# A change to a kernel

A Trainium2 kernel in raw Bass. Each change is traced through the code before it is run; then its result is given, and at the end why.

## The inputs

The reference program's inputs, by name, type and shape:

~~~text
x: float32 [8, 512, 256]
cond_1024: float32 [8, 256]
L0_cond_Wx: float32 [256, 1024]
L0_cond_Wh: float32 [256, 1024]
L0_cond_b: float32 [1024]
L1_cond_w_W: float32 [512, 512]
L1_cond_w_b: float32 [512]
L1_cond_wx_W: float32 [256, 256]
L1_cond_wx_b: float32 [256]
L1_cond_wh_W: float32 [256, 256]
L1_cond_wh_b: float32 [256]
~~~

## The kernel

This version passes the check below.

~~~python
import concourse.bass as bass
from concourse import mybir
from contextlib import ExitStack
def recurrent_layers(nc, x, state0, wx0, wh0, wx1, wh1, biases, out):
    F32 = mybir.dt.float32
    F16 = mybir.dt.float16
    ALU = mybir.AluOpType
    ACT = mybir.ActivationFunctionType
    AX = mybir.AxisListType
    P = 128
    STEPS = 512
    B = 8
    K = 2
    S = K * B
    PART = 2
    SP = K * PART * B
    CH = 4
    CHUNK = CH * S
    BODY = 2 * CH
    LAG = BODY
    M0, M1 = 8, 6
    G, I, F, O = [6, 7], [0, 1], [2, 3], [4, 5]
    HID, OUT, CAND, MEM = [0, 1], [2, 3], [4, 5], [4, 5]
    VS = 64.0
    WS = 64.0
    ACC = VS * WS
    ctx = ExitStack()
    with ctx:
        def sb(name, shape, dt=F32):
            return ctx.enter_context(nc.sbuf_tensor(name, shape, dt))
        def sem(name):
            return ctx.enter_context(nc.semaphore(name))
        xs = sb("xs", [P, STEPS * S])
        stage = sb("stage", [P, 2 * K * (M0 + M1) * P])
        WCOLS = {"wx0": M0 * P, "wh0": M0 * P, "wx1": M1 * P, "wh1": M1 * P}
        wparts = {n: sb(n + "_parts", [P, PART, K, c], F16) for n, c in WCOLS.items()}
        NB, LOW = M0 + M1 + K, 32
        bias = sb("bias", [2 * LOW, P])
        bias_rows = sb("bias_rows", [2 * LOW, P], F16)
        full = sb("full", [2 * LOW, NB, CH, B], F16)
        chosen = sb("chosen", [2 * LOW, NB, CH, B], F16)
        cond = sb("cond", [P, S])
        x_parts = sb("x_parts", [P, 2, CH, K, PART, B], F16)
        x1_parts = sb("x1_parts", [P, 2, CH, K, PART, B], F16)
        h0_parts = sb("h0_parts", [P, K, PART, B], F16)
        h1_parts = sb("h1_parts", [P, K, PART, B], F16)
        h0_all = sb("h0_all", [P, BODY, S])
        h1_all = sb("h1_all", [P, BODY, S, 2])
        z_g = sb("z_g", [P, S])
        z_i = sb("z_i", [P, S])
        z_f = sb("z_f", [P, S])
        z_o = sb("z_o", [P, S])
        g_new = sb("g_new", [P, S])
        i_gate = sb("i_gate", [P, S])
        o_gate = sb("o_gate", [P, S])
        cell_pairs = [sb(f"cell_pairs{i}", [P, 2 * S + 2]) for i in range(2)]
        f_pairs = sb("f_pairs", [P, 2 * S])
        t_cell = sb("t_cell", [P, S])
        z_hid = sb("z_hid", [P, S])
        z_out = sb("z_out", [P, S])
        mem_pairs = sb("mem_pairs", [P, 2, CH, S, 2])
        hid_pairs = sb("hid_pairs", [P, 2 * S])
        mem = sb("mem", [P, 2 * S])
        out_pairs = sb("out_pairs", [P, 2 * S])
        mix_pairs = sb("mix_pairs", [P, 2 * S])
        def bank(name):
            return ctx.enter_context(nc.psum_tensor(name, [P, 512], F32))
        WIDTH = CH * PART * B
        b_i = [bank(f"b_i_mem{i}") for i in range(2)]
        b_f = [bank(f"b_f_cand{i}") for i in range(2)]
        b_g = [bank(f"b_g_hid{i}") for i in range(2)]
        b_o = [bank(f"b_o_out{i}") for i in range(2)]
        BANKS = [b_i, b_f, b_g, b_o]
        def cols(banks, first, tiles):
            return [t[:, first * WIDTH:(first + tiles) * WIDTH]
                    .rearrange("p (t m q b) -> p t m q b", t=CH, m=tiles, q=PART) for t in banks]
        s_i, s_mem = cols(b_i, 0, K), cols(b_i, K, K)
        s_f, s_cand = cols(b_f, 0, K), cols(b_f, K, K)
        s_g, s_hid = cols(b_g, 0, K), cols(b_g, K, K)
        s_o, s_out = cols(b_o, 0, K), cols(b_o, K, K)
        dma_x0, dma_x, dma_small = sem("dma_x0"), sem("dma_x"), sem("dma_small")
        dma_w = {n: sem("dma_" + n) for n in WCOLS}
        out_stored = sem("out_stored")
        rows_zero, full_set, chosen_ready = sem("rows_zero"), sem("full_set"), sem("chosen_ready")
        hi_ready, lo_ready = sem("hi_ready"), sem("lo_ready")
        factors_zero = sem("factors_zero")
        bias_split, bias_ready = sem("bias_split"), sem("bias_ready")
        state_hi, state_ready = sem("state_hi"), sem("state_ready")
        h0_ready, h0_whole = sem("h0_ready"), sem("h0_whole")
        g_summed, i_summed, f_summed, o_summed = sem("g_summed"), sem("i_summed"), sem("f_summed"), sem("o_summed")
        z_g_ready, z_i_ready, z_f_ready, z_o_ready = sem("z_g_ready"), sem("z_i_ready"), sem("z_f_ready"), sem("z_o_ready")
        gi_ready, cell_tanh = sem("gi_ready"), sem("cell_tanh")
        cell_terms, cell_ready = sem("cell_terms"), sem("cell_ready")
        h1_ready, h1_whole, h1_high = sem("h1_ready"), sem("h1_whole"), sem("h1_high")
        hid_summed, cand_summed, out_summed = sem("hid_summed"), sem("cand_summed"), sem("out_summed")
        z_hid_ready, z_out_ready = sem("z_hid_ready"), sem("z_out_ready")
        mem_terms = sem("mem_terms")
        mem_tanh = sem("mem_tanh")
        mix_terms = sem("mix_terms")
        mem_ready = sem("mem_ready")
        x_hi, x_split, x_used = sem("x_hi"), sem("x_split"), sem("x_used")
        x1_ready, x1_hi, x1_split, x1_used = sem("x1_ready"), sem("x1_hi"), sem("x1_split"), sem("x1_used")
        mem_summed, out_ready = sem("mem_summed"), sem("out_ready")
        STAGE_AT, at = {}, 0
        for n, c in WCOLS.items():
            STAGE_AT[n] = at
            at += K * c
        def staged(n):
            return stage[:, STAGE_AT[n]:STAGE_AT[n] + K * WCOLS[n]].rearrange("p (k c) -> p k c", k=K)
        SPLITS = [("wx0", 0, 4 * K * P), ("wh0", 0, 4 * K * P), ("wx1", 0, 3 * K * P), ("wh1", 0, 3 * K * P)]
        DONE = {n: 1 + max(i for i, s in enumerate(SPLITS) if s[0] == n) for n in WCOLS}
        FIRST = 16
        block = ctx.enter_context(nc.Block())
        LOOP_FROM, LOOP_TO = 2 * BODY, STEPS - BODY
        def slots(eng, slot, twice=False):
            for t in range(LOOP_FROM):
                slot(0, 0, t)
            with eng.Fori(LOOP_FROM // BODY, LOOP_TO // BODY, 1) as turn:
                base, base_c = eng.snap(turn * BODY), eng.snap(turn * (BODY // CH))
                more = [eng.snap(turn * (2 * BODY))] if twice else []
                for t in range(BODY):
                    slot(base, base_c, t, *more)
            for t in range(LOOP_TO, STEPS + LAG + 1):
                slot(0, 0, t)
        def when(base, t):
            return None if not isinstance(base, int) else t
        def chunk_of(c0, c):
            return xs[:, bass.ds(c0 * CHUNK + c * CHUNK, CHUNK)]
        def pair(t, par, q):
            return t[:, par].rearrange("p t k q b -> p q (t k) b")[:, q]
        def odd(t):
            return t[:, :].rearrange("p (s two) -> p s two", two=2)[:, :, 1]
        def even(t):
            return t[:, :].rearrange("p (s two) -> p s two", two=2)[:, :, 0]
        def cell_of(t):
            return cell_pairs[t % 2][:, 1:1 + 2 * S].rearrange("p (s two) -> p s two", two=2)[:, :, 0]
        @block.sync
        def _(sp):
            def rows(a, lo, hi):
                return a[:, lo:hi]
            sp.dma_start(staged("wx0"), wx0).then_inc(dma_w["wx0"], 16)
            sp.dma_start(xs[:, 0:FIRST * S], rows(x, 0, FIRST * S)).then_inc(dma_x0, 16)
            sp.dma_start(staged("wh0"), wh0).then_inc(dma_w["wh0"], 16)
            sp.dma_start(staged("wx1"), wx1).then_inc(dma_w["wx1"], 16)
            sp.dma_start(staged("wh1"), wh1).then_inc(dma_w["wh1"], 16)
            sp.dma_start(xs[:, FIRST * S:], rows(x, FIRST * S, STEPS * S)).then_inc(dma_x, 16)
            W = BODY * S
            with sp.Fori(0, STEPS // BODY, 1) as n:
                sp.wait_ge(out_ready, n * 2 + 2)
                sp.dma_start(out[:, bass.ds(n * W, W)], xs[:, bass.ds(n * W, W)]).then_inc(out_stored, 16)
            sp.wait_ge(out_stored, 16 * (STEPS // BODY))
        @block.gpsimd
        def _(pool):
            pool.dma_start(cond[:, :], state0).then_inc(dma_small, 16)
            for at in (0, LOW):
                pool.dma_start(bias[at:at + NB, :], biases).then_inc(dma_small, 16)
            pool.memset(bias_rows[:, :], 0.0).then_inc(rows_zero, 1)
            pool.memset(f_pairs[:, :], 0.0)
            pool.memset(out_pairs[:, :], 0.0)
            pool.memset(hid_pairs[:, :], 0.0).then_inc(factors_zero, 1)
            pool.memset(full[:, :, :, :], VS).then_inc(full_set, 1)
            pool.wait_ge(full_set, 1)
            for at in (0, LOW):
                pool.affine_select(out=chosen[at:at + LOW], in_=full[at:at + LOW], compare_op=ALU.is_equal, fill=0.0,
                                   base=0, pattern=[[-1, NB], [0, CH], [0, B]], channel_multiplier=1).then_inc(chosen_ready, 1)
        @block.scalar
        def _(act):
            def x_high(c, b4):
                act.activation(pair(x_parts, c % 2, 0), chunk_of(b4, c).rearrange("p (a b) -> p a b", b=B),
                               ACT.Copy, scale=VS).then_inc(x_hi, 1)
            act.wait_ge(dma_x0, 16)
            for c in range(2):
                x_high(c, 0)
            for n, lo, hi in SPLITS:
                act.wait_ge(dma_w[n], 16)
                act.activation(wparts[n][:, 0, :, lo:hi], staged(n)[:, :, lo:hi], ACT.Copy, scale=WS).then_inc(hi_ready, 1)
            act.wait_ge(factors_zero, 1)
            def tanh(out_, in_, scale=1 / ACC):
                return act.activation(out_, in_, ACT.Tanh, scale=scale)
            def sigmoid(out_, in_):
                return act.activation(out_, in_, ACT.Sigmoid, scale=1 / ACC)
            def slot(base, b4, t):
                n = when(base, t)
                u = t - LAG
                c, tt = t // CH, t % CH
                l0 = n is None or n < STEPS
                l1 = n is None or LAG <= n < STEPS + LAG
                if l0:
                    act.wait_ge(z_g_ready, base + t + 1)
                    tanh(g_new[:, :], z_g[:, :])
                    act.wait_ge(z_i_ready, base + t + 1)
                    sigmoid(i_gate[:, :], z_i[:, :]).then_inc(gi_ready, 1)
                    act.wait_ge(z_f_ready, base + t + 1)
                    sigmoid(odd(f_pairs), z_f[:, :]).then_inc(cell_terms, 1)
                    act.wait_ge(z_o_ready, base + t + 1)
                    sigmoid(o_gate[:, :], z_o[:, :])
                    act.wait_ge(cell_ready, base + t + 1)
                    tanh(t_cell[:, :], cell_of(t + 1), 1.0).then_inc(cell_tanh, 1)
                if l1:
                    act.wait_ge(z_hid_ready, base + u + 1)
                    sigmoid(odd(hid_pairs), z_hid[:, :]).then_inc(mem_terms, 1)
                if l1:
                    act.wait_ge(mem_ready, base + u + 1)
                    tanh(odd(mix_pairs), odd(mem)).then_inc(mem_tanh, 1)
                    act.wait_ge(z_out_ready, base + u + 1)
                    sigmoid(odd(out_pairs), z_out[:, :]).then_inc(mix_terms, 1)
                if tt == 1 and (n is None or c + 2 < STEPS // CH):
                    act.wait_ge(x_used, b4 + c + 1)
                    x_high(c + 2, b4)
                if tt == 0 and (n is None or 1 <= c <= STEPS // CH):
                    if n is None or c > 2:
                        act.wait_ge(x1_used, b4 + c - 2)
                    act.wait_ge(x1_ready, b4 + c)
                    act.activation(pair(x1_parts, (c - 1) % 2, 0), chunk_of(b4, c - 1).rearrange("p (a b) -> p a b", b=B),
                                   ACT.Copy, scale=VS).then_inc(x1_hi, 1)
            slots(act, slot)
        @block.vector
        def _(dve):
            V = nc.vector
            def parts(t, q):
                return t.rearrange("p k q b -> p q k b")[:, q]
            def add_parts(z, sums, done):
                V.tensor_reduce(z.rearrange("p (m b) -> p m b", b=B), sums.rearrange("p m q b -> p m b q"),
                                AX.X, ALU.add).then_inc(done, 1)
            def heads(t):
                return t.rearrange("p (k b) -> p k b", k=K)
            def pairs_of(t):
                return cell_pairs[t % 2][:, 1:1 + 2 * S].rearrange("p (s two) -> p s two", two=2)
            def steps_of(t, c):
                first = (c % 2) * CH
                return t[:, first:first + CH, :].rearrange("p t s -> p (t s)")
            dve.wait_ge(dma_small, 48)
            for pairs in cell_pairs:
                V.memset(pairs[:, :], 0.0)
            c3 = heads(cond[:, :])
            V.tensor_scalar_mul(parts(h0_parts, 0), c3, VS)
            V.tensor_scalar_mul(parts(h1_parts, 0), c3, VS)
            V.tensor_copy(h1_all[:, (LAG - 1) % BODY, :, 1], cond[:, :]).then_inc(state_hi, 1)
            dve.wait_ge(rows_zero, 1)
            V.tensor_scalar_mul(bias_rows[0:NB, :], bias[0:NB, :], WS)
            V.tensor_scalar_mul(bias_rows[LOW:LOW + NB, :], bias[LOW:LOW + NB, :], WS).then_inc(bias_split, 1)
            dve.wait_ge(state_hi, 1)
            for h in (h0_parts, h1_parts):
                V.scalar_tensor_tensor(out=parts(h, 1), in0=c3, scalar=VS, in1=parts(h, 0),
                                       op0=ALU.mult, op1=ALU.subtract).then_inc(state_ready, 1)
            dve.wait_ge(bias_split, 1)
            V.scalar_tensor_tensor(out=bias_rows[LOW:LOW + NB, :], in0=bias[LOW:LOW + NB, :], scalar=WS,
                                   in1=bias_rows[LOW:LOW + NB, :], op0=ALU.mult, op1=ALU.subtract).then_inc(bias_ready, 1)
            def low(i):
                n, lo, hi = SPLITS[i]
                dve.wait_ge(hi_ready, i + 1)
                for k in range(K):
                    ins = V.scalar_tensor_tensor(out=wparts[n][:, 1, k, lo:hi], in0=staged(n)[:, k, lo:hi], scalar=WS,
                                                 in1=wparts[n][:, 0, k, lo:hi], op0=ALU.mult, op1=ALU.subtract)
                ins.then_inc(lo_ready, 1)
            def x_low(c, b4):
                dve.wait_ge(x_hi, b4 + c + 1)
                V.scalar_tensor_tensor(out=pair(x_parts, c % 2, 1),
                                       in0=chunk_of(b4, c).rearrange("p (a b) -> p a b", b=B), scalar=VS,
                                       in1=pair(x_parts, c % 2, 0), op0=ALU.mult, op1=ALU.subtract).then_inc(x_split, 1)
            dve.wait_ge(dma_x0, 16)
            for c in range(2):
                x_low(c, 0)
            for i in range(len(SPLITS)):
                low(i)
            dve.wait_ge(dma_x, 16)
            def slot(base, b4, t, base2=0):
                n = when(base, t)
                u = t - LAG
                i0, i1 = t % BODY, (t - 1) % BODY
                c, tt = t // CH, t % CH
                l0 = n is None or n < STEPS
                l1 = n is None or LAG <= n < STEPS + LAG
                l1_before = n is None or LAG < n <= STEPS + LAG
                more_x = n is None or c + 2 < STEPS // CH
                have_x1 = n is None or 1 <= c <= STEPS // CH
                g0, g1 = c % 2, (c - LAG // CH) % 2
                if l1_before:
                    dve.wait_ge(mix_terms, base2 + 2 * u)
                    V.tensor_tensor_scan(out=h1_all[:, i1].rearrange("p s two -> p (s two)"), data0=out_pairs[:, :],
                                         data1=mix_pairs[:, :], initial=0.0, op0=ALU.mult, op1=ALU.add).then_inc(h1_whole, 1)
                if l0:
                    dve.wait_ge(g_summed, base + t + 1)
                    add_parts(z_g[:, :], s_g[g0][:, tt], z_g_ready)
                if l1_before:
                    dve.wait_ge(h1_whole, base + u)
                    V.tensor_scalar_mul(parts(h1_parts, 0), heads(h1_all[:, i1, :, 1]), VS).then_inc(h1_high, 1)
                if l0:
                    dve.wait_ge(i_summed, base + t + 1)
                    add_parts(z_i[:, :], s_i[g0][:, tt], z_i_ready)
                if l1_before:
                    dve.wait_ge(h1_high, base + u)
                    V.scalar_tensor_tensor(out=parts(h1_parts, 1), in0=heads(h1_all[:, i1, :, 1]), scalar=VS,
                                           in1=parts(h1_parts, 0), op0=ALU.mult, op1=ALU.subtract).then_inc(h1_ready, 1)
                if l0:
                    dve.wait_ge(f_summed, base + t + 1)
                    add_parts(z_f[:, :], s_f[g0][:, tt], z_f_ready)
                here = chunk_of(b4, c - 1) if have_x1 else None
                if tt == 0 and have_x1:
                    V.tensor_tensor(here, steps_of(h0_all, c - 1), here, ALU.add).then_inc(x1_ready, 1)
                if tt == 1 and have_x1:
                    dve.wait_ge(x1_hi, b4 + c)
                    V.scalar_tensor_tensor(out=pair(x1_parts, (c - 1) % 2, 1), in0=here.rearrange("p (a b) -> p a b", b=B),
                                           scalar=VS, in1=pair(x1_parts, (c - 1) % 2, 0), op0=ALU.mult,
                                           op1=ALU.subtract).then_inc(x1_split, 1)
                if tt == 2 and more_x:
                    x_low(c + 2, b4)
                if (tt == 3 and (n is None or 3 <= c)) or (n is not None and n == STEPS + LAG):
                    result = chunk_of(b4, c - 3)
                    first = (c - 3) % 2 * CH
                    V.tensor_tensor(result, h1_all[:, first:first + CH, :, 1].rearrange("p t s -> p (t s)"), result,
                                    ALU.add).then_inc(out_ready, 1)
                if l0:
                    dve.wait_ge(gi_ready, base + t + 1)
                    V.tensor_tensor(pairs_of(t)[:, :, 1], i_gate[:, :], g_new[:, :], ALU.mult).then_inc(cell_terms, 1)
                    dve.wait_ge(o_summed, base + t + 1)
                    add_parts(z_o[:, :], s_o[g0][:, tt], z_o_ready)
                    dve.wait_ge(cell_terms, base2 + 2 * t + 2)
                    V.tensor_tensor_scan(out=cell_pairs[(t + 1) % 2][:, 0:2 * S], data0=f_pairs[:, :],
                                         data1=cell_pairs[t % 2][:, 1:1 + 2 * S], initial=0.0,
                                         op0=ALU.mult, op1=ALU.add).then_inc(cell_ready, 1)
                if l1:
                    dve.wait_ge(hid_summed, base + u + 1)
                    add_parts(z_hid[:, :], s_hid[g1][:, tt], z_hid_ready)
                    dve.wait_ge(cand_summed, base + u + 1)
                    V.tensor_reduce(mem_pairs[:, g1, tt, :, 0].rearrange("p (m b) -> p m b", b=B),
                                    s_cand[g1][:, tt].rearrange("p m q b -> p m b q"), AX.X, ALU.add).then_inc(mem_terms, 1)
                if l0:
                    dve.wait_ge(cell_tanh, base + t + 1)
                    V.scalar_tensor_tensor(out=parts(h0_parts, 0), in0=heads(o_gate[:, :]), scalar=VS,
                                           in1=heads(t_cell[:, :]), op0=ALU.mult, op1=ALU.mult)
                    V.tensor_tensor(h0_all[:, i0, :], o_gate[:, :], t_cell[:, :], ALU.mult).then_inc(h0_whole, 1)
                if l1:
                    dve.wait_ge(mem_terms, base2 + 2 * u + 2)
                    V.tensor_tensor_scan(out=mem[:, :], data0=hid_pairs[:, :],
                                         data1=mem_pairs[:, g1, tt].rearrange("p s two -> p (s two)"), initial=0.0,
                                         op0=ALU.mult, op1=ALU.add).then_inc(mem_ready, 1)
                if l0:
                    dve.wait_ge(h0_whole, base + t + 1)
                    V.scalar_tensor_tensor(out=parts(h0_parts, 1), in0=heads(h0_all[:, i0, :]), scalar=VS,
                                           in1=parts(h0_parts, 0), op0=ALU.mult, op1=ALU.subtract).then_inc(h0_ready, 1)
                if l1:
                    dve.wait_ge(out_summed, base + u + 1)
                    add_parts(z_out[:, :], s_out[g1][:, tt], z_out_ready)
                    dve.wait_ge(mem_tanh, base + u + 1)
                    V.tensor_tensor(even(mix_pairs), h1_all[:, i1, :, 1], odd(mix_pairs), ALU.subtract).then_inc(mix_terms, 1)
                if tt == 2 and have_x1:
                    dve.wait_ge(mem_summed, b4 + c)
                    V.tensor_reduce(mem_pairs[:, (c - 1) % 2, :, :, 1].rearrange("p t (m b) -> p (t m) b", b=B),
                                    s_mem[(c - 1) % 2].rearrange("p t m q b -> p (t m) b q"), AX.X, ALU.add)
            slots(dve, slot, twice=True)
        @block.tensor
        def _(pe):
            def mm(o, w, rhs, start=False):
                return nc.tensor.matmul(o, w, rhs, start=start, stop=True, skip_group_check=True)
            def tile(n, q, k, m):
                return wparts[n][:, q, k, m * P:(m + 1) * P]
            def biases_in(par):
                row = 0
                for banks in BANKS:
                    for first in (0, K):
                        o = banks[par][:, first * WIDTH:(first + K) * WIDTH] \
                            .rearrange("p (t m q b) -> p m t q b", t=CH, m=K, q=PART)[:, :, :, 0]
                        mm(o, bias_rows[:, :], chosen[:, row:row + K], first == 0)
                        row += K
            def first_layer(par):
                return [(s[par], j, m) for s, ms in ((s_g, G), (s_i, I), (s_f, F), (s_o, O)) for j, m in enumerate(ms)]
            def second_layer(par):
                return [(s[par], j, m) for s, ms in ((s_mem, MEM), (s_hid, HID), (s_out, OUT)) for j, m in enumerate(ms)]
            PER = PART * K
            def inputs(rows, matrix, values, lo, hi):
                for n in range(lo, hi):
                    sums, j, m = rows[n // PER]
                    q, k = n % PER // K, n % K
                    ins = mm(sums[:, :, j].rearrange("p t q b -> p t (q b)"), tile(matrix, q, k, m),
                             values[:, :, k].rearrange("p t q b -> p t (q b)"))
                return ins
            def recurrent(sums, tiles, matrix, h):
                for j, m in enumerate(tiles):
                    for q in range(PART):
                        for k in range(K):
                            ins = mm(sums[:, j].rearrange("p q b -> p (q b)"), tile(matrix, q, k, m),
                                     h[:, k].rearrange("p q b -> p (q b)"))
                return ins
            pe.wait_ge(chosen_ready, 2)
            pe.wait_ge(bias_ready, 1)
            biases_in(0)
            pe.wait_ge(hi_ready, DONE["wx0"])
            pe.wait_ge(lo_ready, DONE["wx0"])
            pe.wait_ge(x_split, 1)
            inputs(first_layer(0), "wx0", x_parts[:, 0], 0, M0 * PER).then_inc(x_used, 1)
            pe.wait_ge(hi_ready, len(SPLITS))
            pe.wait_ge(lo_ready, len(SPLITS))
            pe.wait_ge(state_ready, 2)
            def slot(base, b4, t):
                n = when(base, t)
                u = t - LAG
                c, tt = t // CH, t % CH
                g0, g1 = c % 2, (c - LAG // CH) % 2
                other = (c + 1) % 2
                more = n is None or c + 1 < STEPS // CH
                have_x1 = n is None or 1 <= c <= STEPS // CH
                SHARE = (M0 + M1) * PER // CH
                EARLY = 3
                def x_products(lo, hi):
                    return inputs(first_layer(other), "wx0", x_parts[:, other], lo, hi)
                def x1_products(lo, hi):
                    return inputs(second_layer(other), "wx1", x1_parts[:, other], lo, hi)
                if n is None or n < STEPS:
                    if n != 0:
                        pe.wait_ge(h0_ready, base + t)
                    recurrent(s_g[g0][:, tt], G, "wh0", h0_parts).then_inc(g_summed, 1)
                    recurrent(s_i[g0][:, tt], I, "wh0", h0_parts).then_inc(i_summed, 1)
                    recurrent(s_f[g0][:, tt], F, "wh0", h0_parts).then_inc(f_summed, 1)
                    if n is None or n > LAG:
                        pe.wait_ge(z_out_ready, base + u)
                    recurrent(s_o[g0][:, tt], O, "wh0", h0_parts).then_inc(o_summed, 1)
                if tt == 0 and more:
                    pe.wait_ge(x_split, b4 + c + 2)
                    biases_in(other)
                if tt == 1 and more:
                    x_products(SHARE - 4, SHARE - 1)
                if tt == 2 and more:
                    x_products(M0 * PER - 4, M0 * PER).then_inc(x_used, 1)
                if tt == 3 and have_x1:
                    x1_products(2 * PER + 2, 2 * PER + 4)
                if n is None or LAG <= n < STEPS + LAG:
                    if n != LAG:
                        pe.wait_ge(h1_ready, base + u)
                    else:
                        pe.wait_ge(z_g_ready, base + t + 1)
                    recurrent(s_hid[g1][:, tt], HID, "wh1", h1_parts).then_inc(hid_summed, 1)
                    if n is None or n < STEPS:
                        pe.wait_ge(z_f_ready, base + t + 1)
                    recurrent(s_cand[g1][:, tt], CAND, "wh1", h1_parts).then_inc(cand_summed, 1)
                    if n is None or n < STEPS:
                        pe.wait_ge(z_o_ready, base + t + 1)
                    recurrent(s_out[g1][:, tt], OUT, "wh1", h1_parts).then_inc(out_summed, 1)
                if tt == 0 and more:
                    x_products(0, SHARE - 4)
                elif tt == 0 and have_x1:
                    biases_in(other)
                if tt == 1 and more:
                    x_products(SHARE - 1, M0 * PER - 4)
                if tt == 2 and have_x1:
                    pe.wait_ge(x1_split, b4 + c)
                    x1_products(0, 2 * PER).then_inc(mem_summed, 1)
                    x1_products(2 * PER, 2 * PER + 2)
                if tt == 3 and have_x1:
                    x1_products(2 * PER + 4, M1 * PER).then_inc(x1_used, 1)
            slots(pe, slot)
def kernel(x, cond_1024, L0_cond_Wx, L0_cond_Wh, L0_cond_b, L1_cond_w_W, L1_cond_w_b,
           L1_cond_wx_W, L1_cond_wx_b, L1_cond_wh_W, L1_cond_wh_b):
    import numpy as np
    import concourse.bacc as bacc
    from concourse import mybir as _mybir
    from concourse.bass_utils import run_bass_kernel_spmd
    n, steps, d = x.shape
    p, k = 128, d // 128
    def matrix(w):
        w = np.asarray(w)
        return np.ascontiguousarray(w.reshape(k, p, -1).transpose(1, 0, 2))
    cut = np.asarray
    b0, b_w = cut(L0_cond_b), cut(L1_cond_w_b)
    w_W = np.asarray(L1_cond_w_W)
    arrays = {
        "x": np.ascontiguousarray(np.asarray(x).reshape(n, steps, k, p).transpose(3, 1, 2, 0)).reshape(p, -1),
        "state0": np.ascontiguousarray(np.asarray(cond_1024).reshape(n, k, p).transpose(2, 1, 0)).reshape(p, -1),
        "wx0": matrix(L0_cond_Wx), "wh0": matrix(L0_cond_Wh),
        "wx1": matrix(np.concatenate([w_W[:d], np.asarray(L1_cond_wx_W)], axis=1)),
        "wh1": matrix(np.concatenate([w_W[d:], np.asarray(L1_cond_wh_W)], axis=1)),
        "biases": np.concatenate([cut(v).reshape(-1, p) for v in (
            b0[0:d], L1_cond_wx_b, b0[d:2 * d], L1_cond_wh_b, b0[3 * d:], b_w[:d], b0[2 * d:3 * d], b_w[d:])]),
    }
    nc = bacc.Bacc("TRN2", target_bir_lowering=False, num_devices=1)
    args = [nc.dram_tensor(name, a.shape, _mybir.dt.float32, kind="ExternalInput").ap() for name, a in arrays.items()]
    out = nc.dram_tensor("out", [p, steps * k * n], _mybir.dt.float32, kind="ExternalOutput").ap()
    recurrent_layers(nc, *args, out)
    r = run_bass_kernel_spmd(nc, [arrays], core_ids=[0])
    got = np.asarray(r.results[0]["out"]).reshape(p, steps, k, n)
    return np.ascontiguousarray(got.transpose(3, 1, 2, 0)).reshape(n, steps, d)
~~~

## The check

Each version is built for the chip and then run in the instruction-level simulator with its race detector on. The run must end, and the outputs must be finite and agree with the reference within bounds. A version can fail by a data race, a semaphore race, a deadlock, NaN or inf, wrong values, a read of memory that it has not written, or a refusal by the build. The simulator fills memory that was never written with NaN and refuses most reads of bytes that still belong to an earlier tile.

## Change 1, to the kernel above

~~~diff
--- before.py
+++ after.py
@@ -305,11 +305,10 @@
                                            op1=ALU.subtract).then_inc(x1_split, 1)
                 if tt == 2 and more_x:
                     x_low(c + 2, b4)
-                if (tt == 3 and (n is None or 3 <= c)) or (n is not None and n == STEPS + LAG):
-                    result = chunk_of(b4, c - 3)
-                    first = (c - 3) % 2 * CH
-                    V.tensor_tensor(result, h1_all[:, first:first + CH, :, 1].rearrange("p t s -> p (t s)"), result,
-                                    ALU.add).then_inc(out_ready, 1)
+                if tt == 3 and have_x1:
+                    dve.wait_ge(mem_summed, b4 + c)
+                    V.tensor_reduce(mem_pairs[:, (c - 1) % 2, :, :, 1].rearrange("p t (m b) -> p (t m) b", b=B),
+                                    s_mem[(c - 1) % 2].rearrange("p t m q b -> p (t m) b q"), AX.X, ALU.add)
                 if l0:
                     dve.wait_ge(gi_ready, base + t + 1)
                     V.tensor_tensor(pairs_of(t)[:, :, 1], i_gate[:, :], g_new[:, :], ALU.mult).then_inc(cell_terms, 1)
@@ -344,10 +343,11 @@
                     add_parts(z_out[:, :], s_out[g1][:, tt], z_out_ready)
                     dve.wait_ge(mem_tanh, base + u + 1)
                     V.tensor_tensor(even(mix_pairs), h1_all[:, i1, :, 1], odd(mix_pairs), ALU.subtract).then_inc(mix_terms, 1)
-                if tt == 2 and have_x1:
-                    dve.wait_ge(mem_summed, b4 + c)
-                    V.tensor_reduce(mem_pairs[:, (c - 1) % 2, :, :, 1].rearrange("p t (m b) -> p (t m) b", b=B),
-                                    s_mem[(c - 1) % 2].rearrange("p t m q b -> p (t m) b q"), AX.X, ALU.add)
+                if (tt == 3 and (n is None or 3 <= c)) or (n is not None and n == STEPS + LAG):
+                    result = chunk_of(b4, c - 3)
+                    first = (c - 3) % 2 * CH
+                    V.tensor_tensor(result, h1_all[:, first:first + CH, :, 1].rearrange("p t s -> p (t s)"), result,
+                                    ALU.add).then_inc(out_ready, 1)
             slots(dve, slot, twice=True)
         @block.tensor
         def _(pe):
@@ -355,14 +355,12 @@
                 return nc.tensor.matmul(o, w, rhs, start=start, stop=True, skip_group_check=True)
             def tile(n, q, k, m):
                 return wparts[n][:, q, k, m * P:(m + 1) * P]
-            def biases_in(par):
-                row = 0
-                for banks in BANKS:
-                    for first in (0, K):
-                        o = banks[par][:, first * WIDTH:(first + K) * WIDTH] \
+            def biases_in(par, lo, hi):
+                for i in range(lo, hi):
+                    for j in range(2):
+                        o = BANKS[i][par][:, j * K * WIDTH:(j + 1) * K * WIDTH] \
                             .rearrange("p (t m q b) -> p m t q b", t=CH, m=K, q=PART)[:, :, :, 0]
-                        mm(o, bias_rows[:, :], chosen[:, row:row + K], first == 0)
-                        row += K
+                        mm(o, bias_rows[:, :], chosen[:, (2 * i + j) * K:(2 * i + j + 1) * K], j == 0)
             def first_layer(par):
                 return [(s[par], j, m) for s, ms in ((s_g, G), (s_i, I), (s_f, F), (s_o, O)) for j, m in enumerate(ms)]
             def second_layer(par):
@@ -384,7 +382,7 @@
                 return ins
             pe.wait_ge(chosen_ready, 2)
             pe.wait_ge(bias_ready, 1)
-            biases_in(0)
+            biases_in(0, 0, len(BANKS))
             pe.wait_ge(hi_ready, DONE["wx0"])
             pe.wait_ge(lo_ready, DONE["wx0"])
             pe.wait_ge(x_split, 1)
@@ -400,8 +398,6 @@
                 other = (c + 1) % 2
                 more = n is None or c + 1 < STEPS // CH
                 have_x1 = n is None or 1 <= c <= STEPS // CH
-                SHARE = (M0 + M1) * PER // CH
-                EARLY = 3
                 def x_products(lo, hi):
                     return inputs(first_layer(other), "wx0", x_parts[:, other], lo, hi)
                 def x1_products(lo, hi):
@@ -416,14 +412,13 @@
                         pe.wait_ge(z_out_ready, base + u)
                     recurrent(s_o[g0][:, tt], O, "wh0", h0_parts).then_inc(o_summed, 1)
                 if tt == 0 and more:
-                    pe.wait_ge(x_split, b4 + c + 2)
-                    biases_in(other)
+                    biases_in(other, 0, 1)
                 if tt == 1 and more:
-                    x_products(SHARE - 4, SHARE - 1)
+                    x_products(9, 12)
                 if tt == 2 and more:
-                    x_products(M0 * PER - 4, M0 * PER).then_inc(x_used, 1)
+                    x_products(24, 27)
                 if tt == 3 and have_x1:
-                    x1_products(2 * PER + 2, 2 * PER + 4)
+                    x1_products(10, 13)
                 if n is None or LAG <= n < STEPS + LAG:
                     if n != LAG:
                         pe.wait_ge(h1_ready, base + u)
@@ -436,18 +431,21 @@
                     if n is None or n < STEPS:
                         pe.wait_ge(z_o_ready, base + t + 1)
                     recurrent(s_out[g1][:, tt], OUT, "wh1", h1_parts).then_inc(out_summed, 1)
+                if tt == 0 and (more or have_x1):
+                    biases_in(other, 1 if more else 0, len(BANKS))
                 if tt == 0 and more:
-                    x_products(0, SHARE - 4)
-                elif tt == 0 and have_x1:
-                    biases_in(other)
+                    pe.wait_ge(x_split, b4 + c + 2)
+                    x_products(0, 9)
                 if tt == 1 and more:
-                    x_products(SHARE - 1, M0 * PER - 4)
+                    x_products(12, 24)
+                if tt == 2 and more:
+                    x_products(27, M0 * PER).then_inc(x_used, 1)
                 if tt == 2 and have_x1:
                     pe.wait_ge(x1_split, b4 + c)
                     x1_products(0, 2 * PER).then_inc(mem_summed, 1)
-                    x1_products(2 * PER, 2 * PER + 2)
+                    x1_products(2 * PER, 10)
                 if tt == 3 and have_x1:
-                    x1_products(2 * PER + 4, M1 * PER).then_inc(x1_used, 1)
+                    x1_products(13, M1 * PER).then_inc(x1_used, 1)
             slots(pe, slot)
 def kernel(x, cond_1024, L0_cond_Wx, L0_cond_Wh, L0_cond_b, L1_cond_w_W, L1_cond_w_b,
            L1_cond_wx_W, L1_cond_wx_b, L1_cond_wh_W, L1_cond_wh_b):
~~~

### Trace

1. The hunks, in order.
- DVE, mid slot: the output add (`result`, `h1_all`, `out_ready`) leaves. The `mem_summed` wait and the reduce `s_mem` -> `mem_pairs[...,1]` (bank `b_i[(c-1)%2]`) enter at `tt == 3` instead of `tt == 2`.
- DVE, end of slot: the mem reduce leaves and the output add enters.
- PE `biases_in(par, lo, hi)`: loops over a range of `BANKS`; reads `bias_rows` and `chosen`.
- PE prologue: `biases_in(0, 0, len(BANKS))`.
- PE: `SHARE` and `EARLY` are removed.
- PE, before the second layer: `biases_in(other, 0, 1)` without the `x_split` wait; new product ranges.
- PE, after the second layer: the remaining biases, then the `x_split` wait, new ranges, `x_used` moved.

2. Names and ranges. No use of `SHARE` or `EARLY` is left, and all three calls of `biases_in` pass three arguments. PER = 4, so the first layer has 32 products: 0-9, 9-12, 12-24, 24-27, 27-32. The second layer has 24: 0-8, 8-10, 10-13, 13-24. Each is covered once. The order in `first_layer` is g 0-7, i 8-15, f 16-23, o 24-31; in `second_layer` mem 0-7, hid 8-15, out 16-23.

3. The bias matmuls. For bank i and half j the columns are `j * K * WIDTH`, and `chosen` starts at `(2*i+j)*K`: rows 0,2 for i=0, 4,6 for i=1, up to 12,14. The old `row` counter gave the same. The start flag is `j == 0`, the first matmul in each bank. As the Trainium skill says on PSUM, such a matmul clears the bits over the whole 2 KiB bank in its quadrants, and later ones overwrite where the bit is clear. So half j=1 and the q=1 columns begin fresh. Must no product precede its bank's bias? `x_products(0, 9)` stands after `biases_in(other, 1 if more else 0, len(BANKS))`, in TensorE order, so all four banks are seeded first.

4. Which chunks seed. c=0: `more` true, bank 0 early, banks 1-3 later. Middle c: the same. c=127: `more` false, `have_x1` true, all four later. c=128: likewise. c=129: neither. No bank is seeded twice or skipped.

5. Does the early bias overwrite something still read in `b_i[other]`? Parity `other` was active in chunk c-1, where DVE last read `s_i[other]` in slot t-1. PE begins slot t with `pe.wait_ge(h0_ready, base + t)`, and DVE issues that increment in slot t-1 after the z_i reduce; VectorE is a strict FIFO. For n=0 the bank is unused. `s_mem[other]` was last read in chunk c-2. Example: c=3, n=12 seeds `b_i[0]`, whose mem half was read at t=7. The dropped `x_split` wait guarded only `x_parts`, which biases do not read. Closed.

6. Banks f, g and o, later in the slot. The z_f, z_g, z_o, hid and cand reads of slot t-1 precede h0_ready = t. The `s_out[other]` read follows it, but `pe.wait_ge(z_out_ready, base + u)` stands before the o matmuls, so slot t-1's z_out is done. At n=512 neither wait exists; `pe.wait_ge(h1_ready, base + u)` with u=504 is met only in DVE slot 512, past every read of slot 511. All four biases come after that wait.

7. The mem reduce at `tt == 3`: can PE write `b_i[other]` while DVE reads it? After `mem_summed`, PE issues products 8-24, in `b_g[other]` and `b_o[other]`. In tt=3 the recurrent writes go to parity g0, and g1 = (c-2)%2 = g0. The next write to `b_i[other]` is `recurrent(s_i[g0]...)` at tt=0 of chunk c+1, behind h0_ready, whose increment in slot tt=3 is now issued after the reduce. Example c=1: reduce at t=7, PE at t=8 waits h0_ready >= 8. At the tail, c=128 reduces `b_i[1]` at n=515; from n=516 PE writes only hid, cand and out banks, and c=129 seeds nothing. No bank conflict.

8. Does the reduced data arrive before its first use? Chunk c writes `mem_pairs[(c-1)%2]`; the scan reads `mem_pairs[g1]`, first in chunk c+1, where g1 = (c-1)%2. For c=1: written at t=7, first scanned at t=8. That scan waits on `mem_terms`, whose cand increment is issued by DVE after the reduce, so the read is ordered. In chunk c the scans use the other parity, so nothing is overwritten early.

9. Can the `mem_summed` wait form a cycle? It needs PE slot tt=2, which needs `x1_split` from DVE tt=1 and the z_*_ready signals of tt=2, all earlier in DVE order. DVE at tt=3 has already passed `f_summed` for that slot, which PE issues after mem_summed. At n=515 that is absent, but mem_summed 128 needs only h1_ready 506 (DVE slot 514) and x1_split 128 (slot 513). No cycle.

10. The output add at slot end. Chunk c-3 occupies `h1_all` indices (c-3)%2*4 to +3. Its last step, u=4c-9, is scanned at slot 4c and its `h1_whole` waited there. These entries are next overwritten at u=4c-4, slot 4c+5, i.e. chunk c+1, tt=1. Slot 4c+4 writes index (4c+3)%8, outside the range. So reading at the end of slot 4c+3 is safe. At n=520, c=130 the scan of u=511 and its `h1_whole` wait come first. The increments are c=3..129 plus one: 128 = 2 * 64, as the output DMA expects.

11. `x_used`: it starts at 1 and becomes c+2 in chunk c, now after products 27-32. ACT at tt=1 waits c+1, met in chunk c-1 at tt=2, after the last reader of that `x_parts` half. `x_split` c+2 is set in chunk c-1 at tt=2 (2 from the prologue for c=0), so the moved wait is met, and it stands before the first x product. `x1_used` still follows product 23, and the split pieces at tt=3 rely on the `x1_split` wait of tt=2.

12. Legality: the moved operands keep their shapes, dtypes and engines; DVE reads one PSUM input as before.

13. Weighing: no fault was found. The riskiest new access is the later read of `s_mem` against the next chunk's i matmuls in that bank, closed by `pe.wait_ge(h0_ready, base + t)`. The forecast is that this version ends with matching outputs.

Verdict before the run: it passes the check (chance of passing: 95 in 100).

### Result

The version passed the check.

## Why change 1 passed

A near version failed with a data race:

~~~text
PsumBankConflict: PSUM bank conflict (core 0): PE WRITE(b_i_mem0) and the earlier DVE READ(b_i_mem0) both use PSUM bank 0, partitions 0-31, and nothing orders them: the earlier instruction is DVE instruction #97 and engine PE is only synchronized with DVE instructions through #96.
Prior Instruction I-902 : DVE TensorReduce wait:S[mem_summed]>=1 out=[dt.float32@mem_pairs_set+1:[[256, 128], [2, 64]]] in=[dt.float32@b_i_mem0_set+128:[[512, 128], [16, 8], [1, 8], [8, 2]]] op=AluOpType.add axis=AxisListType.X 
[cut]
~~~

From that version to this one:

~~~diff
--- before.py
+++ after.py
@@ -306,9 +306,8 @@
                 if tt == 2 and more_x:
                     x_low(c + 2, b4)
-                if (tt == 3 and (n is None or 3 <= c)) or (n is not None and n == STEPS + LAG):
-                    result = chunk_of(b4, c - 3)
-                    first = (c - 3) % 2 * CH
-                    V.tensor_tensor(result, h1_all[:, first:first + CH, :, 1].rearrange("p t s -> p (t s)"), result,
-                                    ALU.add).then_inc(out_ready, 1)
+                if tt == 3 and have_x1:
+                    dve.wait_ge(mem_summed, b4 + c)
+                    V.tensor_reduce(mem_pairs[:, (c - 1) % 2, :, :, 1].rearrange("p t (m b) -> p (t m) b", b=B),
+                                    s_mem[(c - 1) % 2].rearrange("p t m q b -> p (t m) b q"), AX.X, ALU.add)
                 if l0:
                     dve.wait_ge(gi_ready, base + t + 1)
@@ -345,8 +344,9 @@
                     dve.wait_ge(mem_tanh, base + u + 1)
                     V.tensor_tensor(even(mix_pairs), h1_all[:, i1, :, 1], odd(mix_pairs), ALU.subtract).then_inc(mix_terms, 1)
-                if tt == 3 and have_x1:
-                    dve.wait_ge(mem_summed, b4 + c)
-                    V.tensor_reduce(mem_pairs[:, (c - 1) % 2, :, :, 1].rearrange("p t (m b) -> p (t m) b", b=B),
-                                    s_mem[(c - 1) % 2].rearrange("p t m q b -> p (t m) b q"), AX.X, ALU.add)
+                if (tt == 3 and (n is None or 3 <= c)) or (n is not None and n == STEPS + LAG):
+                    result = chunk_of(b4, c - 3)
+                    first = (c - 3) % 2 * CH
+                    V.tensor_tensor(result, h1_all[:, first:first + CH, :, 1].rearrange("p t s -> p (t s)"), result,
+                                    ALU.add).then_inc(out_ready, 1)
             slots(dve, slot, twice=True)
         @block.tensor
~~~

The weak spot is the mem reduce, now at `tt == 3`. It reads `s_mem[(c - 1) % 2]` in bank `b_i[other]`, and PE's next write to that bank is `recurrent(s_i[g0][:, tt], I, ...)` in the first slot of chunk c+1. The line between them is `pe.wait_ge(h0_ready, base + t)`. The reduce now stands before the rest of the l0 work of its slot (after the z_f sum), so DVE issues that slot's `h0_ready` increment after it. VectorE is a strict FIFO, so the wait covers the reduce.

The near version differs only in having the reduce at slot end, after the increment, with the output add in its place. Its message names DVE #97, the reduce with `mem_summed>=1` (c=1, t=7), on `b_i_mem0`, with PE synchronized only through #96. At t=7 none of DVE's `l1` or `l1_before` branches runs, so #96 is likely the `h0_ready` instruction, and the unnamed PE write likely the s_i matmul of t=8.

The rule is in the message and the Trainium skill's PSUM page: two engines on one bank and quadrant must be ordered, whatever the columns. The kernel before the change also reduced at slot end, but at `tt == 2`; the `h0_ready` increment of `tt == 3` protected it.

The moved output add is safe: its `h1_all` entries are overwritten only from slot 4c+5.

The trace in hindsight. Step 7 decided it: it found that the `h0_ready` increment of slot `tt == 3` "is now issued after the reduce", with the right example, t=7 against t=8. The near version's conflict is that pair with the order reversed. Recounted: reduce of c=128 at n=515, 128 `out_ready` increments against 2 * 64, `h1_ready` 504 reached in slot 512, `mem_summed` 128 needing `h1_ready` 506, product ranges summing to 32 and 24. The pass settles, for the simulator, the doubts on early bias seeding and the moved `x_split` wait; a chip is not run.

To carry over. When a PSUM read moves within a slot, check whether it stands before or after the increment that the other engine's next write to that bank waits on. A read issued after that increment needs a later one to order it before the write.
